# A change to a kernel

A Trainium2 kernel in raw Bass. Each change is traced through the code before it is run; then its result is given, and at the end why.

## The inputs

From the reference program:

~~~python
kernel_name = 'mk_gnn_resnorm_d2_gnn_r32_68e6a0'
~~~

The reference program's inputs, by name, type and shape:

~~~text
x: float32 [3125, 128]
src: int32 [100000]
dst: int32 [100000]
edge_type_8: int32 [100000]
L0_gnn_W: float32 [2, 8, 128, 128]
L0_gnn_att_q: float32 [2, 128, 1]
L0_gnn_att_k: float32 [2, 128, 1]
L0_gnn_bias: float32 [2, 128]
L1_gnn_W1: float32 [128, 256]
L1_gnn_b1: float32 [256]
L1_gnn_g1: float32 [256]
L1_gnn_beta1: float32 [256]
L1_gnn_W2: float32 [256, 128]
L1_gnn_b2: float32 [128]
L1_gnn_g2: float32 [128]
L1_gnn_beta2: float32 [128]
L1_gnn_W3: float32 [128, 128]
L1_gnn_b3: float32 [128]
L1_gnn_g3: float32 [128]
L1_gnn_beta3: float32 [128]
~~~

## The kernel

This version passes the check below. Parts that the changes do not touch are left out, as marked.

~~~python
from collections import namedtuple
from contextlib import ExitStack
import concourse.bass as bass
from concourse import mybir
F32 = mybir.dt.float32
BF16 = mybir.dt.bfloat16
I32 = mybir.dt.int32
ALU = mybir.AluOpType
ACT = mybir.ActivationFunctionType
AX_X = mybir.AxisListType.X
P = 128
EDGE_SPLIT = 125
GROUP = 256
TURN = 8
WINDOW = 8
TILES_PER_GROUP = 3
COUNT_RING = 8
DIGIT_BITS = 4
DIGITS = 2 ** DIGIT_BITS
MASK_UNIT = 2.0 ** 100
NO_MAX = 1e25
FEW = -1e20
ROWS_RELATION = 24
ROWS = 29
LayerSignals = namedtuple("LayerSignals", "wt wts wqk wqks tr hts mm eva evb aip ait aits staged ais xd fd ld no nd pd cd "
                          "td ptd ud ad kd dd oh cm rn")
ConvSignals = namedtuple("ConvSignals", "y ud ev tr trs mm act bn mm2 y2")
def at_least(engine, semaphore, value):
    if isinstance(value, int) and value <= 0:
        return
    engine.wait_ge(semaphore, value)
def gnn_kernel(nc, x, src, dst, edge_type, W, att_q, att_k, bias,
               W1, b1, g1, beta1, W2, b2, g2, beta2, W3, b3, g3, beta3, out):
    N, F = x.shape
    E = src.shape[0]
    L, R = W.shape[0], W.shape[1]
    NB = -(-N // P)
    FULL, REST = N // P, N % P
    NP = NB * P
    NG_NEEDED = (E + NB * (GROUP - 1)) // GROUP
    TURNS = -(-NG_NEEDED // TURN)
    NG = TURNS * TURN
    GC = -(-NG // P)
    SLOTS = GC * P
    EP = E + GROUP
    EC = E // EDGE_SPLIT
    ROW = F + 2
    WPB = P // WINDOW
    WINS = NB * WPB
    TILES = TILES_PER_GROUP * NG
    TC = -(-TILES // P)
    KEYS = WINDOW * NB
    SHIFT = 7
    assert E // P + WINS <= TILES and KEYS <= 256
    NCH = [(o, min(512, NP - o)) for o in range(0, NP, 512)]
    EPS_LN = 1e-5
    EPS_BN = 1e-5
    PASSES = -(-(N - 1).bit_length() // DIGIT_BITS)
    assert F == P and E % EDGE_SPLIT == 0 and L == 2 and R == 8 and NG <= SLOTS
    def dram(name, shape, dt):
        return nc.dram_tensor(name, shape, dt, kind="Internal").ap()
# ... lines 62 to 70 left out
    with ExitStack() as ctx:
        def sb(name, shape, dt=F32):
            return ctx.enter_context(nc.sbuf_tensor(name, shape, dt))
        def sem(name):
            return ctx.enter_context(nc.semaphore(name))
        bank = [ctx.enter_context(nc.psum_tensor(f"bank{i}", [P, 512], F32)) for i in range(8)]
        ident = sb("ident", [P, P])
        ident_b = sb("ident_b", [P, P], BF16)
        ones = sb("ones", [P, P])
# ... lines 80 to 87 left out
        COUNTS_IN = 3 * WPB * KEYS
# ... lines 89 to 113 left out
        earlier = hT[:, EC:EC + P]
# ... lines 115 to 137 left out
        deg = sb("deg", [P, NB + 1])
# ... lines 139 to 143 left out
        tile_num = sb("tile_num", [P, 6, TC])
# ... lines 145 to 152 left out
        WT = sb("WT", [P, 2, F])
# ... lines 154 to 161 left out
        def tile_array(n, dt=F32):
            a = H1_flat[:, n * TC * P:(n + 1) * TC * P]
            return (a.bitcast(dt) if dt != F32 else a).rearrange("p (c e) -> p c e", e=P)
        srcT, dstT, highT = (tile_array(n, I32) for n in range(3))
        keyT, lowT = (tile_array(n) for n in (3, 4))
        placeT = hT[:, 0:TC * P].rearrange("p (c e) -> p c e", e=P)
        validT = hT[:, TC * P:2 * TC * P].rearrange("p (c e) -> p c e", e=P)
        hTs = sb("hTs", [P, 2, P])
        ai = sb("ai", [P, NB, R])
# ... lines 171 to 174 left out
        msg = sb("msg", [P, TURN, 2, ROW])
        erows = sb("erows", [P, 2, TURN // 2 * GROUP], BF16)
        aiS = sb("aiS", [P, 2, P], BF16)
        logit = sb("logit", [P, 2, GROUP])
        prob = sb("prob", [P, 2, GROUP])
        probT = sb("probT", [P, 2, GROUP])
        neg_max = sb("neg_max", [P, 4])
        here = sb("here", [P, 4])
        lift = sb("lift", [P, 2, GROUP])
        neg_old = sb("neg_old", [P, 4])
        shrink = sb("shrink", [P, 4])
        cnt = sb("cnt", [P, 2])
        cjunk = sb("cjunk", [P, GROUP])
        stat = sb("stat", [P, 6, NB])
        bst = sb("bst", [P, 6, 2])
        part_id = sb("part_id", [P, 1])
        s_x, s_dst, s_w, s_par, s_lists = sem("s_x"), sem("s_dst"), sem("s_w"), sem("s_par"), sem("s_lists")
        s_zero, s_pad, s_iota = sem("s_zero"), sem("s_pad"), sem("s_iota")
        s_const, s_below, s_start, s_start_sb = sem("s_const"), sem("s_below"), sem("s_start"), sem("s_start_sb")
        s_next, s_ready, s_load, s_number, s_before, s_place, s_moved = (
            sem(n) for n in ("s_next", "s_ready", "s_load", "s_number", "s_before", "s_place", "s_moved"))
        sort_chain, s_record = sem("sort_chain"), sem("s_record")
        scattered = [sem(f"scattered{i}") for i in range(PASSES)]
        s_offs, s_blk, s_blk_st, s_blk_ld = sem("s_offs"), sem("s_blk"), sem("s_blk_st"), sem("s_blk_ld")
        s_groups, s_rows, s_rows_st = sem("s_groups"), sem("s_rows"), sem("s_rows_st")
        s_fG, s_colT, s_col = sem("s_fG"), sem("s_colT"), sem("s_col")
        s_fresh, s_blkf = sem("s_fresh"), sem("s_blkf")
        dve_chain = sem("dve_chain")
        act_chain = sem("act_chain")
        act_turn, pool_turn, dve_turn = sem("act_turn"), sem("pool_turn"), sem("dve_turn")
        s_out = sem("s_out")
        s_win_deg, s_win_n, s_tiles, s_keep, s_keep_bc = (sem(n) for n in ("s_win_deg", "s_win_n", "s_tiles", "s_keep", "s_keep_bc"))
        s_dest_st, s_dest_ld, s_tile_edges, s_keys, s_keyT = (
            sem(n) for n in ("s_dest_st", "s_dest_ld", "s_tile_edges", "s_keys", "s_keyT"))
# ... lines 209 to 211 left out
        s_h = sem("s_h")
        LS = [LayerSignals(*(None if name in unused else sem(f"L{l}_{name}") for name in LayerSignals._fields)) for l, unused in ((0, ("oh", "cm", "rn")), (1, ("kd", "dd")))]
# ... lines 214 to 216 left out
        CS = ConvSignals(*(sem(f"conv_{name}") for name in ConvSignals._fields))
        QN = len(NCH)
        def conv_before(c):
            return c * NB, c * QN, (c + 1) * QN if c else 0
        block = ctx.enter_context(nc.Block())
        @block.sync
        def _(sp):
# ... lines 224 to 232 left out
            def sort():
                lists = (src_list, dst_list, type_list)
                for n, whole in enumerate(lists):
                    sp.dma_start(plain[:, n, :], whole[0:E, :].rearrange("(p c) o -> p (c o)", p=EDGE_SPLIT)).then_inc(s_load, 16)
                for n in range(PASSES):
                    sp.wait_ge(s_moved, n + 1)
                    sp.dma_start(records, sorted_by[n].rearrange("(p c) n -> p c n", p=EDGE_SPLIT)).then_inc(s_load, 16)
                sp.wait_ge(s_place, PASSES + 1)
                for n, whole in enumerate(lists):
                    sp.dma_start(whole[0:E, :].rearrange("(p c) o -> p (c o)", p=EDGE_SPLIT), plain[:, n, :]).then_inc(s_load, 16)
                sp.wait_ge(s_load, 16 * (PASSES + 6))
# ... lines 244 to 273 left out
            for l in range(L):
# ... lines 275 to 281 left out
                def load_rows(i, h):
                    sp.dma_start(erows[0:ROWS, h, :],
                                 edge_rows[:, bass.ds((i * TURN + h * (TURN // 2)) * GROUP, TURN // 2 * GROUP)]
                                 ).then_inc(er_loaded[h], 16)
# ... lines 286 to 291 left out
                HALF = TILES_PER_GROUP * TURN // 2
                def store_counts(i, h):
                    dests = nc.values_load_multi_w_load_instructions(
                        dest_row[0:1, bass.ds((2 * i + h) * HALF, HALF)], engines=(mybir.EngineType.SP,),
                        min_val=0, max_val=WINS + COUNT_RING - 1,
                        skip_runtime_bounds_check_because="a window, or a spare place by the tile's number")[1]
                    for j in range(HALF):
                        tile = (2 * i + h) * HALF + j
                        k = (h * HALF + j) % COUNT_RING
                        sp.wait_ge(s.rn, tile + 1)
                        sp.dma_start(counts[bass.ds(dests[j], 1), :, :].rearrange("w p k -> (w p) k"),
                                     running[:, k, :]).then_inc(counted[k], 16)
# ... lines 304 to 323 left out
            def load_counts(c, b, k):
                if not isinstance(b, int) or b >= 3:
                    sp.wait_ge(CS.ud, c * NB + b - 2)
                elif c:
                    sp.wait_ge(CS.ud, c * NB)
                sp.dma_start(count_in[:, k, :, :], counts[bass.ds(b * WPB, WPB), :, :].rearrange("w p k -> p w k")
                             ).then_inc(counts_in[k], 16)
            for c in range(3):
# ... lines 332 to 336 left out
                for b in range(NB // 3 * 3, NB):
                    load_counts(c, b, b % 3)
            sp.wait_ge(s_h, L + 1)
            sp.dma_start(out[0:FULL * P, :].rearrange("(b p) f -> p b f", p=P), hN[:, 0:FULL, :]).then_inc(s_out, 16)
            sp.dma_start(out[FULL * P:N, :], hN[0:REST, FULL, :]).then_inc(s_out, 16)
            sp.wait_ge(s_out, 32)
        @block.gpsimd
        def _(pool):
# ... lines 345 to 348 left out
            pool.iota(iota_row[:, :], pattern=[[1, P]], base=0, channel_multiplier=0,
                      allow_small_or_imprecise_dtypes=True).then_inc(s_iota, 1)
            pool.iota(block_minus[:, :], pattern=[[1, NB]], base=-NB, channel_multiplier=0,
                      allow_small_or_imprecise_dtypes=True).then_inc(s_iota, 1)
            pool.iota(group_id[:, :], pattern=[[P, GC]], base=0, channel_multiplier=1,
                      allow_small_or_imprecise_dtypes=True).then_inc(s_iota, 1)
            pool.iota(part_id[:, :], pattern=[[1, 1]], base=0, channel_multiplier=1,
                      allow_small_or_imprecise_dtypes=True).then_inc(s_iota, 1)
            pool.iota(iota_keys[:, :], pattern=[[1, max(WINS, KEYS)]], base=0, channel_multiplier=0,
                      allow_small_or_imprecise_dtypes=True).then_inc(s_iota, 1)
            pool.iota(tile_id[:, :], pattern=[[P, TC]], base=0, channel_multiplier=1,
                      allow_small_or_imprecise_dtypes=True).then_inc(s_iota, 1)
            def move_record(n, j):
                if not isinstance(j, int) or j:
                    pool.wait_ge(scattered[n], 16 * j)
                    pool.sem_inc(pool_turn, 1)
                pool.tensor_copy(place_now[:, :], place_i[:, bass.ds(j, 1)]).then_inc(s_record, 1)
                pool.tensor_copy(record_now[:, :], records[:, bass.ds(j, 1), :].rearrange("p o n -> p (o n)")).then_inc(s_record, 1)
                pool.wait_ge(s_record, 2 * (n * EC + j + 1))
                pool.sem_inc(pool_turn, 1)
                pool.indirect_dma_start(sorted_by[n], bass.IndirectOffsetOnAxis(ap=place_now[:, :], axis=0),
                                        record_now[:, :], None).then_inc(scattered[n], 16)
# ... lines 371 to 381 left out
            for c in range(GC):
                for whole, there in ((src_list, srcG), (dst_list, dstG), (type_list, typG)):
                    pool.indirect_dma_start(there[:, c, :], None, whole,
                                            bass.IndirectOffsetOnAxis(ap=offs_i[:, c:c + 1], axis=0)).then_inc(s_groups, 16)
            def gathers(i, first, done, staged, index, source, width):
                for h in range(2):
                    if not first:
                        pool.wait_ge(done, (i - 1) * TURN + (h + 1) * (TURN // 2))
                        pool.sem_inc(pool_turn, 1)
                    pool.tensor_copy(stage[:, h, :], index[:, bass.ds(i * 2 * TURN + h * TURN, TURN)]).then_inc(staged, 1)
                    pool.wait_ge(staged, i * 2 + h + 1)
                    pool.sem_inc(pool_turn, 1)
# ... lines 394 to 399 left out
            def all_gathers(done, staged, index, source, width):
                gathers(0, True, done, staged, index, source, width)
                with pool.Fori(1, TURNS) as i:
                    gathers(i, False, done, staged, index, source, width)
# ... lines 404 to 419 left out
        def _(dve):
            chain = [0]
            def link(ins):
                chain[0] += 1
                ins.then_inc(dve_chain, 1)
                dve.wait_ge(dve_chain, chain[0])
            dve.wait_ge(s_iota, 6)
# ... lines 427 to 458 left out
            dve.scalar_tensor_tensor(junk, dst_sp, 1.0, dst_next, ALU.mult, ALU.is_gt,
                                     accum_out=below[:, NB + 1:NB + 2]).then_inc(s_below, 1)
            dve.wait_ge(s_start, 1)
            link(dve.tensor_copy(start[:, :], bank[0][:, 0:NB + 2]))
            link(dve.tensor_scalar(unsorted[:, :], start[:, NB + 1:NB + 2], 1.5, None, ALU.is_gt))
            dve.engine_nop().then_inc(s_blk, 1)
            def sort():
                steps = [0]
                def then(ins):
                    steps[0] += 1
                    ins.then_inc(sort_chain, 1)
                    dve.wait_ge(sort_chain, steps[0])
                dve.wait_ge(s_load, 16 * 3)
# ... lines 472 to 475 left out
                for n in range(PASSES):
# ... lines 477 to 483 left out
                    for d in range(DIGITS):
                        then(dve.tensor_scalar(same, digit, float(d), 0.0, ALU.is_equal, ALU.add,
                                               accum_out=number[0:EDGE_SPLIT, 0, d:d + 1]))
                    dve.engine_nop().then_inc(s_number, 1)
                    dve.wait_ge(s_before, n + 1)
                    then(dve.tensor_copy(number[:, 1:3, :], bank[0][:, 0:2 * DIGITS].rearrange("p (i d) -> p i d", i=2)))
# ... lines 490 to 499 left out
                    then(dve.tensor_copy(place_i, place_of))
                    dve.engine_nop().then_inc(s_place, 1)
                dve.wait_ge(s_load, 16 * (3 + PASSES))
                for n in range(3):
                    then(dve.tensor_copy(plain[:, n, :], records[:, :, n]))
                dve.engine_nop().then_inc(s_place, 1)
            with dve.If(dve.value_load(unsorted[0:1, 0:1], min_val=0, max_val=1) == 1):
                sort()
# ... lines 508 to 525 left out
            link(dve.tensor_scalar(blk128[:, :], blk[:, :], float(NB), float(P), ALU.add, ALU.mult))
            dve.engine_nop().then_inc(s_offs, 1)
            dve.engine_nop().then_inc(s_blk, 1)
            dve.wait_ge(s_groups, 16 * 3 * GC)
            link(dve.scalar_tensor_tensor(fG[:, 0, :, :], srcG[:, :, :], float(R), typG[:, :, :], ALU.mult, ALU.add))
            for c in range(GC):
                link(dve.tensor_scalar(fG[:, 1, c, :], dstG[:, c, :], blk128[:, c:c + 1], None, ALU.subtract))
            dve.engine_nop().then_inc(s_fG, 1)
            typ = typG[:, :, :].rearrange("p c e -> p (c e)")
            for r in range(R):
# ... lines 536 to 543 left out
            link(dve.tensor_tensor(rowsG[:, R + 2, :], sqi[:, 0, :], sqi[:, 1, :], ALU.subtract))
            dve.engine_nop().then_inc(s_rows, 1)
            for h in range(2):
                dve.wait_ge(s_colT, h + 1)
                link(dve.tensor_copy(row_col[:, :, h], bank[1 + h][:, 0:SLOTS]))
                dve.engine_nop().then_inc(s_col, 1)
            dve.wait_ge(s_blk_ld, 16)
            link(dve.tensor_copy(blk_bc[0:1, 1:SLOTS + 1], blk_row[:, 0:SLOTS]))
# ... lines 552 to 558 left out
            dve.wait_ge(s_w, 16 * 4 * L)
            def blocks(first, count):
                return nc.values_load_multi_w_load_instructions(
                    blk_row[0:1, bass.ds(first, count)], engines=(mybir.EngineType.DVE,), min_val=0, max_val=NB,
                    skip_runtime_bounds_check_because="a group's block is 0 to NB by its construction")[1]
            def per_block(column):
                return column.unsqueeze(2).to_broadcast([P, NB, F])
            def square_root(n):
                dve.engine_nop().then_inc(sq_req, 1)
                dve.wait_ge(sq_done, n + 1)
            def layer_norm(buf, result, n):
                square = H1[:, 0, :].rearrange("p (b f) -> p b f", f=F)
                link(dve.tensor_reduce(stat[:, 0, :], buf[:, :, :], AX_X, ALU.add))
                link(dve.tensor_scalar(stat[:, 0, :], stat[:, 0, :], 1.0 / F, None, ALU.mult))
                link(dve.tensor_tensor(buf[:, :, :], buf[:, :, :], per_block(stat[:, 0, :]), ALU.subtract))
                link(dve.tensor_tensor(square, buf[:, :, :], buf[:, :, :], ALU.mult))
                link(dve.tensor_reduce(stat[:, 1, :], square, AX_X, ALU.add))
                link(dve.tensor_scalar(stat[:, 1, :], stat[:, 1, :], 1.0 / F, EPS_LN, ALU.mult, ALU.add))
                square_root(n)
                link(dve.reciprocal(stat[:, 2, :], stat[:, 1, :]))
                link(dve.tensor_tensor(result[:, :, :], buf[:, :, :], per_block(stat[:, 2, :]), ALU.mult))
            def tiles_of_windows():
                n_win, start_w, n_tiles, end_t, first_t, off_w, t = (win[:, i, :] for i in range(7))
                one_row = ones[:, 0:1].to_broadcast([P, WINS])
                link(dve.tensor_tensor(win[:, 6, :].rearrange("p (b w) -> p b w", w=WPB),
                                       deg[:, 0:NB].unsqueeze(2).to_broadcast([P, NB, WPB]),
                                       in_window[:, :].unsqueeze(1).to_broadcast([P, NB, WPB]), ALU.mult))
                dve.engine_nop().then_inc(s_win_deg, 1)
                dve.wait_ge(s_win_n, 1)
                link(dve.tensor_copy(n_win, bank[0][:, 0:WINS]))
# ... lines 589 to 598 left out
                for c in range(TC):
                    link(dve.tensor_scalar(t, first_t, tile_id[:, c:c + 1], None, ALU.is_le))
                    link(dve.scalar_tensor_tensor(n_win, end_t, tile_id[:, c:c + 1], t, ALU.is_gt, ALU.mult))
                    for n, (a, scalar, op) in enumerate(((iota_keys[:, 0:WINS], 1.0, ALU.mult), (off_w, tile_num[:, 5, c:c + 1], ALU.add),
                                                         (end_t, 1.0, ALU.mult), (first_t, 1.0, ALU.mult))):
                        link(dve.scalar_tensor_tensor(t, a, scalar, n_win, op, ALU.mult, accum_out=tile_num[:, n, c:c + 1]))
                window, first_edge, end, first, last, _ = (tile_num[:, n, :] for n in range(6))
                link(dve.tensor_scalar(tile_off[:, :], first_edge, float(E), None, ALU.add))
                link(dve.tensor_scalar(last, tile_id[:, :], 1.0, None, ALU.add))
                link(dve.tensor_tensor(last, last, end, ALU.is_equal))
                spare = win[:, 6, 0:TC]
                link(dve.tensor_copy(win_i[:, 0:1], part_id[:, 0:1]))
                link(dve.tensor_single_scalar(win_i[:, 0:1], win_i[:, 0:1], COUNT_RING - 1, ALU.bitwise_and))
                link(dve.tensor_scalar(win[:, 5, 0:1], win_i[:, 0:1], float(WINS), None, ALU.add))
                link(dve.tensor_scalar(spare, window, win[:, 5, 0:1], None, ALU.subtract))
                link(dve.tensor_tensor(spare, spare, last, ALU.mult))
                link(dve.tensor_scalar(tile_dest[:, :], spare, win[:, 5, 0:1], None, ALU.add))
                dve.engine_nop().then_inc(s_tiles, 1)
                link(dve.tensor_tensor(first, first, tile_id[:, :], ALU.not_equal))
                link(dve.tensor_tensor(keyT, ident[:, :].unsqueeze(1).to_broadcast([P, TC, P]),
                                       first.unsqueeze(2).to_broadcast([P, TC, P]), ALU.mult))
                dve.engine_nop().then_inc(s_keep, 1)
                for n in range(-(-TC // 4)):
                    w = min(4, TC - 4 * n) * P
                    dve.wait_ge(s_keep_bc, 1)
                    link(dve.tensor_copy(keep[:, 512 * n:512 * n + w], bank[1 + n][:, 0:w]))
                dve.wait_ge(s_tile_edges, 16 * 2 * TC)
                link(dve.tensor_scalar(window, window, float(WINDOW), None, ALU.mult))
                link(dve.tensor_tensor(placeT, dstT, window.unsqueeze(2).to_broadcast([P, TC, P]), ALU.subtract))
                link(dve.tensor_scalar(validT, placeT, 0.0, float(WINDOW - 1), ALU.max, ALU.min))
                link(dve.tensor_tensor(validT, validT, placeT, ALU.is_equal))
                link(dve.tensor_single_scalar(highT, srcT, SHIFT, ALU.arith_shift_right))
                link(dve.scalar_tensor_tensor(keyT, placeT, float(NB), highT, ALU.mult, ALU.add))
                link(dve.scalar_tensor_tensor(keyT, keyT, 1.0, validT, ALU.add, ALU.mult))
                link(dve.tensor_scalar(keyT, keyT, -1.0, None, ALU.add))
                link(dve.tensor_single_scalar(highT, srcT, P - 1, ALU.bitwise_and))
                link(dve.tensor_copy(lowT, highT))
                dve.engine_nop().then_inc(s_keys, 1)
                dve.wait_ge(s_keyT, 1)
                for n in range(-(-TC // 4)):
                    w = min(4, TC - 4 * n) * P
                    link(dve.tensor_copy(key_col[:, 512 * n:512 * n + w], bank[1 + n][:, 0:w]))
                    link(dve.tensor_copy(low_col[:, 512 * n:512 * n + w], bank[4 + n][:, 0:w]))
            for l in range(L):
                s = LS[l]
                if l:
                    tiles_of_windows()
                link(dve.memset(acc_flat, 0.0))
                link(dve.memset(neg_max[:, :], NO_MAX))
                dve.engine_nop().then_inc(s_h, 1)
                for r in range(R):
                    dve.wait_ge(s.wt, r + 1)
                    if r >= 2:
                        dve.wait_ge(s.wqk, r - 1)
                    dve.tensor_copy(WT[:, r % 2, :], bank[6 + r % 2][:, 0:P]).then_inc(s.wts, 1)
                dve.wait_ge(s.wqk, R)
                dve.tensor_copy(Wqk[:, :, :], bank[5][:, 0:2 * R].rearrange("p (r o) -> p o r", o=2)).then_inc(s.wqks, 1)
                for b in range(NB):
                    dve.wait_ge(s.tr, b + 1)
                    if b >= 2:
                        dve.wait_ge(s.mm, b - 1)
                    dve.tensor_copy(hTs[:, b % 2, :], bank[6 + b % 2][:, 0:P]).then_inc(s.hts, 1)
                    dve.wait_ge(s.mm, b + 1)
                    if b >= 2:
                        dve.wait_ge(rows_stored[l][b % 2], 16 * (b // 2))
                    half = 3 * (b % 2)
                    link(dve.tensor_copy(rows_out[:, b % 2, R // 2:R, 0:F],
                                         bank[half + 1][:, :].rearrange("p (r f) -> p r f", f=F)))
                    link(dve.tensor_copy(rows_out[:, b % 2, :, F + 1], bank[half + 2][:, R:2 * R]))
                    dve.tensor_copy(ai[:, b, :], bank[half + 2][:, 0:R]).then_inc(s.evb, 1)
                dve.wait_ge(s.evb, NB)
                link(dve.tensor_copy(ai_parts[:, :, 0:R], ai[:, :, :]))
                link(dve.tensor_tensor(ai_rest[:, :, :], ai[:, :, :], ai_parts[:, :, 0:R], ALU.subtract))
                link(dve.tensor_copy(ai_parts[:, :, R:2 * R], ai_rest[:, :, :]))
                link(dve.tensor_tensor(ai_rest[:, :, :], ai_rest[:, :, :], ai_parts[:, :, R:2 * R], ALU.subtract))
                dve.tensor_copy(ai_parts[:, :, 2 * R:3 * R], ai_rest[:, :, :]).then_inc(s.aip, 1)
                def accumulate(g, k, b):
                    dve.wait_ge(s.ud, g + 1)
                    dve.wait_ge(s.cd, g + 1)
                    at_least(dve, s.ad, g)
                    dve.scalar_tensor_tensor(acc[:, bass.ds(b, 1), :].rearrange("p o c -> p (o c)"),
                                             acc[:, bass.ds(b, 1), :].rearrange("p o c -> p (o c)"),
                                             shrink[:, k % 4:k % 4 + 1],
                                             bank[4 + k % 2][:, 0:ROW], ALU.mult, ALU.add).then_inc(s.ad, 1)
                def move_probs(g, k):
                    dve.wait_ge(s.td, g + 1)
                    at_least(dve, s.ud, g - 1)
                    dve.tensor_copy(probT[:, k % 2, :], bank[2 + k % 2][:, 0:GROUP]).then_inc(s.ptd, 1)
                def maximum(g, k, b):
                    m, prev = k % 4, (k + 3) % 4
                    dve.wait_ge(s.fd, g + 1)
                    at_least(dve, s.pd, g - 1)
                    if l == 0:
                        at_least(dve, s.kd, g - 1)
                    dve.sem_inc(dve_turn, 1)
                    dve.tensor_tensor_reduce(logit[:, k % 2, :], bank[k % 2][:, 0:GROUP], lift[:, k % 2, :], 1.0, -3e38,
                                             ALU.add, ALU.max, here[:, m:m + 1]).then_inc(s.ld, 1)
                    at_least(dve, s.nd, g)
                    dve.tensor_tensor(neg_old[:, m:m + 1], neg_max[:, prev:prev + 1], fresh[:, bass.ds(g, 1)],
                                      ALU.max).then_inc(s.no, 1)
                    at_least(dve, s.cd, g - 3)
                    dve.wait_ge(s.ld, g + 1)
                    dve.wait_ge(s.no, g + 1)
                    dve.scalar_tensor_tensor(neg_max[:, m:m + 1], here[:, m:m + 1], -1.0, neg_old[:, m:m + 1],
                                             ALU.mult, ALU.min).then_inc(s.nd, 1)
                    if l == 0:
                        at_least(dve, s.dd, g)
                        dve.tensor_scalar(cjunk[:, :], logit[:, k % 2, :], FEW, 0.0, ALU.is_gt, ALU.add,
                                          accum_out=cnt[:, k % 2:k % 2 + 1]).then_inc(s.kd, 1)
                        dve.wait_ge(s.kd, g + 1)
                        dve.tensor_tensor(deg[:, bass.ds(b, 1)], deg[:, bass.ds(b, 1)], cnt[:, k % 2:k % 2 + 1],
                                          ALU.add).then_inc(s.dd, 1)
                def tile_one_hots(g, k, j):
                    t, place = g * TILES_PER_GROUP + j, (k * TILES_PER_GROUP + j) % (2 * TILES_PER_GROUP)
                    at_least(dve, s.cm, t + 1 - 2 * TILES_PER_GROUP)
                    dve.tensor_scalar(oh_low[:, place, :], iota_b[:, 0:P], low_col[:, bass.ds(t, 1)], None,
                                      ALU.is_equal).then_inc(s.oh, 1)
                    dve.tensor_scalar(oh_key[:, place, :], iota_b[:, :], key_col[:, bass.ds(t, 1)], None,
                                      ALU.is_equal).then_inc(s.oh, 1)
                def run_counts(g, k, i, j):
                    t, kt = g * TILES_PER_GROUP + j, k * TILES_PER_GROUP + j
                    dve.wait_ge(s.cm, (g + 1) * TILES_PER_GROUP)
                    at_least(dve, counted[kt % COUNT_RING],
                             16 * (i * (TURN * TILES_PER_GROUP // COUNT_RING) + kt // COUNT_RING))
                    at_least(dve, s.rn, t)
                    dve.scalar_tensor_tensor(running[:, kt % COUNT_RING, :], running[:, (kt - 1) % COUNT_RING, :],
                                             keep[:, bass.ds(t, 1)],
                                             bank[6 + j // 2][:, (j % 2) * KEYS:(j % 2 + 1) * KEYS],
                                             ALU.mult, ALU.add).then_inc(s.rn, 1)
                def turn(i):
                    first = isinstance(i, int)
                    b = [None, None, *blocks(0, TURN)] if first else blocks(i * TURN - 2, TURN + 2)
                    for k in range(TURN):
                        g = i * TURN + k
                        if not first or k >= 2:
                            accumulate(g - 2, (k - 2) % TURN, b[k])
                        if l:
                            for j in range(TILES_PER_GROUP):
                                if not first or k >= 2:
                                    run_counts(g - 2, (k - 2) % TURN, i if k >= 2 else i - 1, j)
                                tile_one_hots(g, k, j)
                        elif not first or k >= 1:
                            move_probs(g - 1, (k - 1) % TURN)
                        maximum(g, k, b[k + 2])
                turn(0)
                with dve.Fori(1, TURNS) as i:
                    turn(i)
                b = blocks(NG - 2, 2)
                accumulate(NG - 2, TURN - 2, b[0])
                if l:
                    for g, k in ((NG - 2, TURN - 2), (NG - 1, TURN - 1)):
                        for j in range(TILES_PER_GROUP):
                            run_counts(g, k, TURNS - 1, j)
                else:
                    move_probs(NG - 1, TURN - 1)
                accumulate(NG - 1, TURN - 1, b[1])
                dve.wait_ge(s.ad, NG)
# ... lines 756 to 759 left out
                link(dve.tensor_scalar(hN[:, :, :], hN[:, :, :], 0.0, None, ALU.max))
            dve.wait_ge(LS[0].dd, NG)
            link(dve.tensor_tensor(hN[:, :, :], hN[:, :, :], xN[:, :, :], ALU.add))
            layer_norm(hN, xN, 0)
# ... lines 764 to 768 left out
            for c in range(3):
                s = CS
                _, chunks, acts = conv_before(c)
                dve.engine_nop().then_inc(s.y, 1)
                halves = 2 if c == 0 else 1
                if c == 0:
# ... lines 775 to 789 left out
                for v in range(halves):
                    link(dve.tensor_scalar(H1[:, v, :], H1[:, v, :], bst[:, 2, v:v + 1],
                                           bn_par[:, 2, col + v:col + v + 1], ALU.mult, ALU.add))
                dve.engine_nop().then_inc(s.bn, 1)
                for q, (o, n) in enumerate(NCH):
                    dve.wait_ge(s.mm2, chunks + q + 1)
# ... lines 796 to 803 left out
            layer_norm(hN, hN, 5)
            dve.engine_nop().then_inc(s_h, 1)
        @block.scalar
        def _(act):
            def blocks(first, count):
                return nc.values_load_multi_w_load_instructions(
                    blk_row[0:1, bass.ds(first, count)], engines=(mybir.EngineType.Activation,), min_val=0, max_val=NB,
                    skip_runtime_bounds_check_because="a group's block is 0 to NB by its construction")[1]
            act.wait_ge(s_const, 1)
            act.wait_ge(s_blk_ld, 16)
            for l in range(L):
# ... lines 815 to 830 left out
                def stage_ai(g, k, b):
                    at_least(act, s.xd, g - 1)
                    act.sem_inc(act_turn, 1)
                    act.activation(aiS[:, k % 2, :], aiT[:, bass.ds(b, 1), :].rearrange("p o d -> p (o d)"),
                                   ACT.Copy).then_inc(s.ais, 1)
                def exps(g, k):
                    m = k % 4
                    act.wait_ge(s.nd, g + 1)
                    at_least(act, s.td, g - 1)
                    act.activation(prob[:, k % 2, :], logit[:, k % 2, :], ACT.Exp, bias=neg_max[:, m:m + 1]).then_inc(s.pd, 1)
                    at_least(act, s.ad, g - 3)
                    act.activation(shrink[:, m:m + 1], neg_old[:, m:m + 1], ACT.Exp, bias=neg_max[:, m:m + 1],
                                   scale=-1.0).then_inc(s.cd, 1)
                def lifts(g, k):
                    act.wait_ge(s.xd, g + 1)
                    at_least(act, s.ld, g - 1)
                    act.activation(lift[:, k % 2, :], bank[k % 2][:, 0:GROUP], ACT.Relu, scale=-0.8).then_inc(s.fd, 1)
                def move_probs(g, k):
                    act.wait_ge(s.td, g + 1)
                    at_least(act, s.ud, g - 1)
                    act.activation(probT[:, k % 2, :], bank[2 + k % 2][:, 0:GROUP], ACT.Copy).then_inc(s.ptd, 1)
                def turn(i):
                    first = isinstance(i, int)
                    b = blocks(i * TURN + 1, TURN)
                    for k in range(TURN):
                        g = i * TURN + k
                        if not first or k >= 1:
                            exps(g - 1, (k - 1) % TURN)
                        stage_ai(g + 1, (k + 1) % TURN, b[k])
                        if l and (not first or k >= 1):
                            move_probs(g - 1, (k - 1) % TURN)
                        lifts(g, k)
# ... lines 863 to 869 left out
            def square_root(n, what):
                act.wait_ge(sq_req, n + 1)
                act.activation(what, what, ACT.Sqrt).then_inc(sq_done, 1)
# ... lines 873 to 875 left out
            for c in range(3):
# ... lines 877 to 880 left out
                def scale_sums(b, k):
                    act.wait_ge(s.ud, done + b + 1)
                    act.sem_inc(act_turn, 1)
                    act.activation(hN[:, bass.ds(b, 1), :].rearrange("p o f -> p (o f)"), bank[k][:, 0:F], ACT.Copy,
                                   scale=dinv[:, bass.ds(b, 1)]).then_inc(s.ev, 1)
                with act.Fori(0, NB // 3) as i:
                    for k in range(3):
# ... lines 888 to 903 left out
        def _(pe):
            pe.wait_ge(s_const, 1)
            pe.wait_ge(s_below, 1)
            pe.matmul(bank[0][:, 0:NB + 2], ones[0:EDGE_SPLIT, :], below[:, :], start=True, stop=True).then_inc(s_start, 1)
            pe.wait_ge(s_blk, 1)
            with pe.If(pe.value_load(unsorted[0:1, 0:1], min_val=0, max_val=1) == 1):
                for n in range(PASSES):
                    pe.wait_ge(s_number, n + 1)
                    pe.matmul(bank[0][:, 0:DIGITS], earlier, number[:, 0, :], start=True, stop=True)
                    pe.matmul(bank[0][:, DIGITS:2 * DIGITS], ones[:, :], number[:, 0, :], start=True, stop=True).then_inc(s_before, 1)
            pe.wait_ge(s_fG, 1)
            for h in range(2):
                for c in range(GC):
                    ins = pe.transpose(bank[1 + h][:, c * P:(c + 1) * P], fG[:, 0, c, h * P:(h + 1) * P], ident[:, :])
                ins.then_inc(s_colT, 1)
            pe.wait_ge(s_blkf, 1)
            pe.matmul(bank[0][:, 0:SLOTS], ones[0:1, :], fresh[0:1, :], start=True, stop=True).then_inc(s_fresh, 1)
            for l in range(L):
                s = LS[l]
                h = xN if l == 0 else hN
                loads = 32 * TURNS * l
                row_loads = 16 * TURNS * l
                if l:
                    pe.wait_ge(s_win_deg, 1)
                    pe.matmul(bank[0][:, 0:WINS], ones[:, :], win[:, 6, :], start=True, stop=True).then_inc(s_win_n, 1)
                    pe.wait_ge(s_keep, 1)
                    for n in range(TC):
                        ins = pe.matmul(bank[1 + n // 4][:, (n % 4) * P:(n % 4 + 1) * P], ones[:, :], keyT[:, n, :],
                                        start=True, stop=True)
                    ins.then_inc(s_keep_bc, 1)
                    pe.wait_ge(s_keys, 1)
                    for n in range(TC):
                        pe.transpose(bank[1 + n // 4][:, (n % 4) * P:(n % 4 + 1) * P], keyT[:, n, :], ident[:, :])
                        ins = pe.transpose(bank[4 + n // 4][:, (n % 4) * P:(n % 4 + 1) * P], lowT[:, n, :], ident[:, :])
                    ins.then_inc(s_keyT, 1)
                pe.wait_ge(s_h, l + 1)
                for r in range(R):
                    if r >= 2:
                        pe.wait_ge(s.wts, r - 1)
                    pe.transpose(bank[6 + r % 2][:, 0:P], Wsb[:, l, r, :], ident[:, :]).then_inc(s.wt, 1)
                    pe.wait_ge(s.wts, r + 1)
                    pe.matmul(bank[5][:, 2 * r:2 * r + 2], WT[:, r % 2, :], qk[:, l, :], start=True, stop=True).then_inc(s.wqk, 1)
                def transpose_block(b):
                    if b >= 2:
                        pe.wait_ge(s.hts, b - 1)
                    pe.transpose(bank[6 + b % 2][:, 0:P], h[:, b, :], ident[:, :]).then_inc(s.tr, 1)
                transpose_block(0)
                pe.wait_ge(s.wqks, 1)
                for b in range(NB):
# ... lines 953 to 959 left out
                    for j in range(2):
                        pe.matmul(bank[half + j][:, :], hTs[:, b % 2, :],
                                  Wsb[:, l, j * (R // 2):(j + 1) * (R // 2), :].rearrange("p r f -> p (r f)"), start=True, stop=True)
                    pe.matmul(bank[half + 2][:, 0:2 * R], hTs[:, b % 2, :], Wqk[:, :, :].rearrange("p o r -> p (o r)"),
                              start=True, stop=True).then_inc(s.mm, 1)
                pe.wait_ge(s.aip, 1)
                pe.wait_ge(s.eva, NB)
                for b in range(NB):
                    there = bank[b // 8][0:ROWS_RELATION, :].bitcast(BF16)
                    ins = pe.transpose(there[:, (b % 8) * P:(b % 8 + 1) * P], ai_parts[:, b, :], ident_b[:, :])
                ins.then_inc(s.ait, 1)
                pe.wait_ge(s.aits, -(-NB // 8))
                def logits(g, k, i):
                    hb = k // (TURN // 2)
                    pe.wait_ge(s.ais, g + 1)
                    at_least(pe, s.ld, g - 1)
                    pe.wait_ge(er_loaded[hb], row_loads + 16 * (i + 1))
                    there = bank[k % 2]
                    cols = erows[:, hb, (k % (TURN // 2)) * GROUP:(k % (TURN // 2) + 1) * GROUP]
                    pe.matmul(there[:, 0:GROUP], mask_w[:, :], cols, start=True, stop=False)
                    pe.matmul(there[:, 0:GROUP], aiS[:, k % 2, :], cols, start=False, stop=False)
                    pe.wait_ge(gathered[k], loads + 32 * (i + 1))
                    for t in range(2):
                        ins = pe.matmul(there[:, t * P:(t + 1) * P], msg[:, k, t, F + 1:F + 2].to_broadcast([P, P]), ident[:, :],
                                        start=False, stop=(t == 1))
                    ins.then_inc(s.xd, 1)
                def turn_probs(g, k):
                    pe.wait_ge(s.pd, g + 1)
                    at_least(pe, s.ptd, g - 1)
                    for t in range(2):
                        ins = pe.transpose(bank[2 + k % 2][:, t * P:(t + 1) * P], prob[:, k % 2, t * P:(t + 1) * P], ident[:, :])
                    ins.then_inc(s.td, 1)
                def sums(g, k):
                    pe.wait_ge(s.ptd, g + 1)
                    at_least(pe, s.ad, g - 1)
                    for t in range(2):
                        ins = pe.matmul(bank[4 + k % 2][:, 0:ROW], probT[:, k % 2, t * P:(t + 1) * P], msg[:, k, t, :],
                                        start=(t == 0), stop=(t == 1))
                    ins.then_inc(s.ud, 1)
                def count_edges(g, k):
                    at_least(pe, s.rn, g * TILES_PER_GROUP)
                    for j in range(TILES_PER_GROUP):
                        place = (k * TILES_PER_GROUP + j) % (2 * TILES_PER_GROUP)
                        pe.wait_ge(s.oh, 2 * (g * TILES_PER_GROUP + j + 1))
                        pe.matmul(bank[6 + j // 2][:, (j % 2) * KEYS:(j % 2 + 1) * KEYS], oh_low[:, place, :],
                                  oh_key[:, place, :], start=True, stop=True).then_inc(s.cm, 1)
                def turn(i):
                    first = isinstance(i, int)
                    for k in range(TURN):
                        g = i * TURN + k
                        logits(g, k, i)
                        if not first or k >= 2:
                            sums(g - 2, (k - 2) % TURN)
                        if l and (not first or k >= 2):
                            count_edges(g - 2, (k - 2) % TURN)
                        if not first or k >= 1:
                            turn_probs(g - 1, (k - 1) % TURN)
# ... lines 1017 to 1026 left out
            for c in range(3):
# ... lines 1028 to 1031 left out
                def block_sums(b, k, turn):
                    at_least(pe, s.ev, done + b - 2)
                    pe.wait_ge(counts_in[k], 16 * (c * (NB // 3 + (k < NB % 3)) + turn + 1))
                    for j in range(NB):
                        pe.matmul(bank[k][:, 0:F], by_source_block[:, k, :, j], work[:, j, :],
                                  start=(j == 0), stop=False)
                    pe.matmul(bank[k][:, 0:F], ident[:, :], work[:, bass.ds(b, 1), :].rearrange("p o f -> p (o f)"),
                              start=False, stop=True).then_inc(s.ud, 1)
                for k in range(3):
                    block_sums(k, k, 0)
# ... lines 1042 to 1047 left out
                for q, (o, n) in enumerate(NCH):
                    if q >= 2:
                        pe.wait_ge(s.trs if c == 0 else s.act, acts + q - 1)
                    for j in range(n // P):
                        ins = pe.transpose(bank[q % 2][:, j * P:(j + 1) * P], hN[:, o // P + j, :], ident[:, :])
                    ins.then_inc(s.tr, 1)
                if c == 0:
                    pe.wait_ge(s.trs, len(NCH))
                    for m, (v, (o, n)) in enumerate((v, ch) for v in range(2) for ch in NCH):
                        if m >= 4:
                            pe.wait_ge(s.act, m - 3)
                        pe.matmul(bank[2 + m % 4][:, 0:n], W1sb[:, v * P:(v + 1) * P], hT[:, o:o + n],
                                  start=True, stop=True).then_inc(s.mm, 1)
                pe.wait_ge(s.bn, c + 1)
                for q, (o, n) in enumerate(NCH):
                    if q >= 2:
                        pe.wait_ge(s.y2, chunks + q - 1)
                    for j in range(n // P):
# ... lines 1066 to 1072 left out
                        else:
                            ins = pe.transpose(there, H1[:, 0, nodes], ident[:, :])
                    ins.then_inc(s.mm2, 1)
_INS = ["x", "src", "dst", "edge_type_8", "L0_gnn_W", "L0_gnn_att_q", "L0_gnn_att_k", "L0_gnn_bias",
        "L1_gnn_W1", "L1_gnn_b1", "L1_gnn_g1", "L1_gnn_beta1", "L1_gnn_W2", "L1_gnn_b2", "L1_gnn_g2", "L1_gnn_beta2",
        "L1_gnn_W3", "L1_gnn_b3", "L1_gnn_g3", "L1_gnn_beta3"]
def kernel(**inputs):
# ... lines 1080 to 1085 left out
    for name in _INS:
        a = _np.ascontiguousarray(inputs[name])
        arrays[f"in_{name}_dram"] = a
        args.append(nc.dram_tensor(f"in_{name}_dram", a.shape, _mybir.dt.from_np(a.dtype), kind="ExternalInput").ap())
    out = nc.dram_tensor("out_0_dram", inputs["x"].shape, _mybir.dt.float32, kind="ExternalOutput").ap()
# ... lines 1091 to 1094 left out
~~~

## The check

Each version is built for the chip and then run in the instruction-level simulator with its race detector on. The run must end, and the outputs must be finite and agree with the reference within bounds. A version can fail by a data race, a semaphore race, a deadlock, NaN or inf, wrong values, a read of memory that it has not written, or a refusal by the build. The simulator fills memory that was never written with NaN and refuses most reads of bytes that still belong to an earlier tile. The race detector takes semaphore waits and drains, with what follows from them, as order. Queue order serves between TensorE's matmuls and transposes, except in the row-tile case below; on another engine it does not order a compute instruction's write after an earlier compute instruction's read, whatever the distance. It also counts as data races, when nothing orders them, two engines on one PSUM bank and 32-partition quadrant, reads included; two matmuls from different row tiles of one tiling mode into one bank and quadrant; and two Pool instructions in which different Q7 cores both read or both write the same 16 partitions, the cores being counted from each operand's start partition. A wait on an engine's compute instruction covers its earlier compute instructions. Most reads of SBUF or PSUM bytes last written under another tensor's name are refused, padding included.

## Change 1, to the kernel above

~~~diff
--- before.py
+++ after.py
@@ -184,7 +184,7 @@
         neg_old = sb("neg_old", [P, 4])
         shrink = sb("shrink", [P, 4])
         cnt = sb("cnt", [P, 2])
-        cjunk = sb("cjunk", [P, GROUP])
+        cjunk = sb("cjunk", [P, 2, GROUP])
         stat = sb("stat", [P, 6, NB])
         bst = sb("bst", [P, 6, 2])
         part_id = sb("part_id", [P, 1])
@@ -618,6 +618,8 @@
                 link(dve.tensor_tensor(keyT, ident[:, :].unsqueeze(1).to_broadcast([P, TC, P]),
                                        first.unsqueeze(2).to_broadcast([P, TC, P]), ALU.mult))
                 dve.engine_nop().then_inc(s_keep, 1)
+            def keys_of_tiles():
+                window = tile_num[:, 0, :]
                 for n in range(-(-TC // 4)):
                     w = min(4, TC - 4 * n) * P
                     dve.wait_ge(s_keep_bc, 1)
@@ -639,13 +641,14 @@
                     w = min(4, TC - 4 * n) * P
                     link(dve.tensor_copy(key_col[:, 512 * n:512 * n + w], bank[1 + n][:, 0:w]))
                     link(dve.tensor_copy(low_col[:, 512 * n:512 * n + w], bank[4 + n][:, 0:w]))
+                dve.engine_nop().then_inc(s_keys, 1)
             for l in range(L):
                 s = LS[l]
+                dve.engine_nop().then_inc(s_h, 1)
                 if l:
                     tiles_of_windows()
                 link(dve.memset(acc_flat, 0.0))
                 link(dve.memset(neg_max[:, :], NO_MAX))
-                dve.engine_nop().then_inc(s_h, 1)
                 for r in range(R):
                     dve.wait_ge(s.wt, r + 1)
                     if r >= 2:
@@ -653,11 +656,15 @@
                     dve.tensor_copy(WT[:, r % 2, :], bank[6 + r % 2][:, 0:P]).then_inc(s.wts, 1)
                 dve.wait_ge(s.wqk, R)
                 dve.tensor_copy(Wqk[:, :, :], bank[5][:, 0:2 * R].rearrange("p (r o) -> p o r", o=2)).then_inc(s.wqks, 1)
-                for b in range(NB):
+                def move_block(b):
                     dve.wait_ge(s.tr, b + 1)
                     if b >= 2:
                         dve.wait_ge(s.mm, b - 1)
                     dve.tensor_copy(hTs[:, b % 2, :], bank[6 + b % 2][:, 0:P]).then_inc(s.hts, 1)
+                move_block(0)
+                for b in range(NB):
+                    if b + 1 < NB:
+                        move_block(b + 1)
                     dve.wait_ge(s.mm, b + 1)
                     if b >= 2:
                         dve.wait_ge(rows_stored[l][b % 2], 16 * (b // 2))
@@ -672,6 +679,8 @@
                 link(dve.tensor_copy(ai_parts[:, :, R:2 * R], ai_rest[:, :, :]))
                 link(dve.tensor_tensor(ai_rest[:, :, :], ai_rest[:, :, :], ai_parts[:, :, R:2 * R], ALU.subtract))
                 dve.tensor_copy(ai_parts[:, :, 2 * R:3 * R], ai_rest[:, :, :]).then_inc(s.aip, 1)
+                if l:
+                    keys_of_tiles()
                 def accumulate(g, k, b):
                     dve.wait_ge(s.ud, g + 1)
                     dve.wait_ge(s.cd, g + 1)
@@ -684,7 +693,7 @@
                     dve.wait_ge(s.td, g + 1)
                     at_least(dve, s.ud, g - 1)
                     dve.tensor_copy(probT[:, k % 2, :], bank[2 + k % 2][:, 0:GROUP]).then_inc(s.ptd, 1)
-                def maximum(g, k, b):
+                def maximum(g, k):
                     m, prev = k % 4, (k + 3) % 4
                     dve.wait_ge(s.fd, g + 1)
                     at_least(dve, s.pd, g - 1)
@@ -696,18 +705,23 @@
                     at_least(dve, s.nd, g)
                     dve.tensor_tensor(neg_old[:, m:m + 1], neg_max[:, prev:prev + 1], fresh[:, bass.ds(g, 1)],
                                       ALU.max).then_inc(s.no, 1)
+                def new_maximum(g, k):
+                    m = k % 4
                     at_least(dve, s.cd, g - 3)
                     dve.wait_ge(s.ld, g + 1)
                     dve.wait_ge(s.no, g + 1)
                     dve.scalar_tensor_tensor(neg_max[:, m:m + 1], here[:, m:m + 1], -1.0, neg_old[:, m:m + 1],
                                              ALU.mult, ALU.min).then_inc(s.nd, 1)
-                    if l == 0:
-                        at_least(dve, s.dd, g)
-                        dve.tensor_scalar(cjunk[:, :], logit[:, k % 2, :], FEW, 0.0, ALU.is_gt, ALU.add,
-                                          accum_out=cnt[:, k % 2:k % 2 + 1]).then_inc(s.kd, 1)
-                        dve.wait_ge(s.kd, g + 1)
-                        dve.tensor_tensor(deg[:, bass.ds(b, 1)], deg[:, bass.ds(b, 1)], cnt[:, k % 2:k % 2 + 1],
-                                          ALU.add).then_inc(s.dd, 1)
+                def count_group(g, k):
+                    dve.wait_ge(s.ld, g + 1)
+                    at_least(dve, s.dd, g - 1)
+                    dve.tensor_scalar(cjunk[:, k % 2, :], logit[:, k % 2, :], FEW, 0.0, ALU.is_gt, ALU.add,
+                                      accum_out=cnt[:, k % 2:k % 2 + 1]).then_inc(s.kd, 1)
+                def add_degrees(g, k, b):
+                    dve.wait_ge(s.kd, g + 1)
+                    at_least(dve, s.dd, g)
+                    dve.tensor_tensor(deg[:, bass.ds(b, 1)], deg[:, bass.ds(b, 1)], cnt[:, k % 2:k % 2 + 1],
+                                      ALU.add).then_inc(s.dd, 1)
                 def tile_one_hots(g, k, j):
                     t, place = g * TILES_PER_GROUP + j, (k * TILES_PER_GROUP + j) % (2 * TILES_PER_GROUP)
                     at_least(dve, s.cm, t + 1 - 2 * TILES_PER_GROUP)
@@ -734,12 +748,20 @@
                             accumulate(g - 2, (k - 2) % TURN, b[k])
                         if l:
                             for j in range(TILES_PER_GROUP):
+                                if j == TILES_PER_GROUP - 1:
+                                    maximum(g, k)
                                 if not first or k >= 2:
                                     run_counts(g - 2, (k - 2) % TURN, i if k >= 2 else i - 1, j)
+                                if j == TILES_PER_GROUP - 1:
+                                    new_maximum(g, k)
                                 tile_one_hots(g, k, j)
-                        elif not first or k >= 1:
-                            move_probs(g - 1, (k - 1) % TURN)
-                        maximum(g, k, b[k + 2])
+                        else:
+                            if not first or k >= 1:
+                                move_probs(g - 1, (k - 1) % TURN)
+                            maximum(g, k)
+                            count_group(g, k)
+                            new_maximum(g, k)
+                            add_degrees(g, k, b[k + 2])
                 turn(0)
                 with dve.Fori(1, TURNS) as i:
                     turn(i)
@@ -926,16 +948,6 @@
                 if l:
                     pe.wait_ge(s_win_deg, 1)
                     pe.matmul(bank[0][:, 0:WINS], ones[:, :], win[:, 6, :], start=True, stop=True).then_inc(s_win_n, 1)
-                    pe.wait_ge(s_keep, 1)
-                    for n in range(TC):
-                        ins = pe.matmul(bank[1 + n // 4][:, (n % 4) * P:(n % 4 + 1) * P], ones[:, :], keyT[:, n, :],
-                                        start=True, stop=True)
-                    ins.then_inc(s_keep_bc, 1)
-                    pe.wait_ge(s_keys, 1)
-                    for n in range(TC):
-                        pe.transpose(bank[1 + n // 4][:, (n % 4) * P:(n % 4 + 1) * P], keyT[:, n, :], ident[:, :])
-                        ins = pe.transpose(bank[4 + n // 4][:, (n % 4) * P:(n % 4 + 1) * P], lowT[:, n, :], ident[:, :])
-                    ins.then_inc(s_keyT, 1)
                 pe.wait_ge(s_h, l + 1)
                 for r in range(R):
                     if r >= 2:
@@ -969,6 +981,18 @@
                     ins = pe.transpose(there[:, (b % 8) * P:(b % 8 + 1) * P], ai_parts[:, b, :], ident_b[:, :])
                 ins.then_inc(s.ait, 1)
                 pe.wait_ge(s.aits, -(-NB // 8))
+                if l:
+                    pe.wait_ge(s_keep, 1)
+                    for n in range(TC):
+                        ins = pe.matmul(bank[1 + n // 4][:, (n % 4) * P:(n % 4 + 1) * P], ones[:, :], keyT[:, n, :],
+                                        start=True, stop=True)
+                    ins.then_inc(s_keep_bc, 1)
+                    pe.wait_ge(s_keys, 1)
+                    for n in range(TC):
+                        pe.transpose(bank[1 + n // 4][:, (n % 4) * P:(n % 4 + 1) * P], keyT[:, n, :], ident[:, :])
+                        ins = pe.transpose(bank[4 + n // 4][:, (n % 4) * P:(n % 4 + 1) * P], lowT[:, n, :], ident[:, :])
+                    ins.then_inc(s_keyT, 1)
+                    pe.wait_ge(s_keys, 2)
                 def logits(g, k, i):
                     hb = k // (TURN // 2)
                     pe.wait_ge(s.ais, g + 1)
~~~

### Trace

1. Hunks in order.
 - `cjunk` becomes `[P, 2, GROUP]`, 1 KiB more per partition.
 - `tiles_of_windows` is cut after the `s_keep` increment. Its tail becomes `keys_of_tiles`, which touches keyT, placeT, validT, `keep`, `key_col`, `low_col` and banks 1 to 6, and ends in a second `s_keys` increment.
 - The `s_h` increment moves ahead of `tiles_of_windows` and the memsets.
 - The hTs copy becomes `move_block`, one block ahead (banks 6/7, `s.tr`, `s.mm`, `s.hts`).
 - `keys_of_tiles()` runs after `s.aip`.
 - `maximum` splits into `maximum`, `new_maximum`, `count_group` and `add_degrees`.
 - `turn` gets a new order.
 - On PE the keep matmuls and key transposes move after the `s.aits` wait, followed by `pe.wait_ge(s_keys, 2)`.

2. `cjunk`. The visible writer is `cjunk[:, k % 2, :]`, shape [P, 256], matching `logit[:, k % 2, :]`. The SBUF total cannot be formed because declarations are left out; growth is 1 KiB.

3. `s_h` early. For l=1 the preceding DVE instruction is the linked `hN` max, so hN is complete when the nop fires. Can PE then meet DVE in a bank? PE first needs `s_win_deg` and writes bank 0, and DVE reads that bank after `s_win_n`. PE next passes `s_h` >= 2, transposes Wsb into bank 6, and stops at `pe.wait_ge(s.wts, r + 1)`, which DVE meets only after all of `tiles_of_windows`. Bank 0 is next written by the block matmuls, behind `pe.wait_ge(s.wqks, 1)`, which also follows the linked `n_win` copy. Bank 6's earlier readers precede `dve.wait_ge(s.ad, NG)` of layer 0. Does PE need the memsets? `acc` is read by `accumulate` on DVE, and `neg_max` is read on ACT after `s.nd`. The passing code had PE read hN after the memset of acc, so those two cannot share bytes. Other waiters on `s_h` may sit in left-out lines.

4. `move_block`. DVE: move 0 (tr>=1, hts=1); b=0: move 1 (tr>=2, hts=2), then mm>=1; b=1: move 2 waits tr>=3 and mm>=1, then mm>=2. Slot 0 of hTs was read by matmul 0, and mm>=1 covers that. In general move b+1 waits mm>=b, which covers block b-1, the earlier user of that slot. PE's `transpose_block(b+1)` waits hts>=b, so bank 6+(b+1)%2 has been copied out. Deadlock? DVE needs tr b+2 before evacuating block b. The PE loop head, 953 to 959, is left out. Whether transpose b+1 is issued before or after mm b, it needs hts b, given by move b-1; mm b needs move b and evacuations up to b-1 at most, all already past. At b=NB-1 no move is made, and the total is NB increments. No cycle shows.

5. Moved PE block. Removed from the front: waits `s_keep`, `s_keys` 1. Both return later. Banks: PE writes 1+n//4 after `s.aip` 1 (DVE has finished reading banks 1, 2, 4, 5, 6, 7, since `wait_ge(s.evb, NB)` precedes it), `s.eva` NB (ACT's reads of half banks), and `s.aits` at its full count (ACT's reads of the ai transposes). DVE copies to `keep` after `s_keep_bc`, linked. The key transposes into the same banks wait `s_keys` 1, issued after those copies. The last copies, `key_col` and `low_col`, are linked, then `s_keys` becomes 2, and `logits` writes banks 0/1 only after that. Both `s_keys` increments come from DVE in order, with `wait_ge(s_keyT, 1)` between them, so the wait for 1 cannot be met by the second increment.

6. keyT lifetime. `tiles_of_windows` writes ident*first, PE reads it before `s_keep_bc`, and `keys_of_tiles` overwrites it after that. Between them now lie the layer preparations. Do `rows_out`, `ai_parts`, `ai_rest` or `aiT` share bytes with H1 or hT? Their declarations are left out; the printed neighbours `hTs` and `ai` are own tensors. `window` is rebound from `tile_num[:, 0, :]`. The other names (srcT, dstT, `highT`) are outer ones. The gathers that raise `s_tile_edges` depend on Pool lines left out; they were needed earlier before, and are needed later now, so that wait gains no new dependency.

7. Layer 0 loop. At g, `maximum` waits pd>=g-1 and kd>=g-1, so logit slot g%2 is free of ACT's and `count_group`'s reads for g-2. `here[m]`, last read by `new_maximum(g-4)`: pd>=g-1 means exp(g-2) finished, itself behind nd>=g-1. `neg_old[m]`, read by ACT's shrink for g-4: exp(g-2) comes after it on ACT, and a wait covers earlier instructions. `count_group` waits ld>=g+1 for its input and dd>=g-1, which covers add(g-2), the reader of `cnt[:, g%2]`; kd>=g-1 covers the cjunk slot. `add_degrees` waits kd>=g+1 and dd>=g. Try g=0: kd -1, dd -1 and dd 0 are skipped, while ld>=1 and kd>=1 remain. g=2: kd>=1, dd>=1. The last g gives dd=NG, matching the later wait. `new_maximum` keeps cd, ld and no waits, so the ACT bias is ordered. ACT and DVE both reading logit is no conflict in SBUF.

8. deg reaching `tiles_of_windows`: the final add precedes the last accumulate on DVE, and `wait_ge(s.ad, NG)` covers it.

9. Layer 1 order at g: accumulate(g-2), counts j=0,1 with one-hots, `maximum(g)`, counts j=2, `new_maximum(g)`, one-hots j=2. Could `maximum(g)` await something now issued after it? It needs fd g+1. ACT's lifts(g) follows `move_probs(g-1)`, needing td g, which PE issues after logits(g), sums(g-2) and count_edges(g-2). count_edges(g-2) needs rn>=3(g-2), finished in DVE trip g-1, and oh for g-2, finished in trip g-2. turn_probs(g-1) needs pd g, hence nd g, from trip g-1. sums(g-2) needs ptd g-1 and ad g-3, both past. Nothing from the tail of trip g is required.

10. SP's part: the last tile of a half, g', is counted in trip g'+2, now after `maximum(g'+2)`, which needs logits(g'+2) and the next erows half. The old code already needed it: `run_counts(g')` waits cm of g', which PE issues after logits(g'+2). No new SP cycle through rows. The ring wait `counted` needs only the tile eight back, whose rn is past.

11. Banks 6/7: count_edges(g-1) waits rn>=3(g-1), including the delayed j=2 read. One-hot places: cm>=t-5 precedes each write. With k=0,1 in the first turn run_counts is skipped, yet `maximum` and `new_maximum` run at j=2 outside that condition. The last turn's remaining counts are unchanged, giving rn its full total.

12. Weighing. No fault closes on the printed lines. The riskiest new access is PE writing banks 1 to 6 for keep and keys after the layer preparation; the `s.aip`, `s.eva`, `s.aits` waits before it and `pe.wait_ge(s_keys, 2)` after it close it. What remains is aliasing of H1/hT in left-out declarations, unseen waiters on `s_h`, and 1 KiB of space. The forecast is a pass.

Verdict before the run: it passes the check (chance of passing: 82 in 100).

### Result

The version passed the check.

## Why change 1 passed

A near version failed with a data race:

~~~text
PsumBankConflict: PSUM bank conflict (core 0): DVE READ(bank1) and the earlier PE WRITE(bank1) both use PSUM bank 1, partitions 0-31, and nothing orders them: the earlier instruction is PE instruction #3659 and engine DVE is only synchronized with PE instructions through #3651.
Prior Instruction I-7345 :  PE Matmult out=[dt.float32@bank1_set+128:[[512, 128], [1, 128]]] in=[dt.float32@ident_set:[[128, 128], [1, 128]], dt.float32@msg_set+519:[[2080, 128], [0, 128]]] start_tensor_calc=False stop_tensor_calc=True tile_size=(128, 128) tile_position=(0, 0)  update:S[L1_xd]++1
[cut]
~~~

From that version to this one:

~~~diff
--- before.py
+++ after.py
@@ -642,4 +642,5 @@
                     link(dve.tensor_copy(key_col[:, 512 * n:512 * n + w], bank[1 + n][:, 0:w]))
                     link(dve.tensor_copy(low_col[:, 512 * n:512 * n + w], bank[4 + n][:, 0:w]))
+                dve.engine_nop().then_inc(s_keys, 1)
             for l in range(L):
                 s = LS[l]
@@ -992,4 +993,5 @@
                         ins = pe.transpose(bank[4 + n // 4][:, (n % 4) * P:(n % 4 + 1) * P], lowT[:, n, :], ident[:, :])
                     ins.then_inc(s_keyT, 1)
+                    pe.wait_ge(s_keys, 2)
                 def logits(g, k, i):
                     hb = k // (TURN // 2)
~~~

The weakest point is the handover from the moved key transposes to the group loop. PE writes them into banks from 1 and 4, and DVE copies them to `key_col` and `low_col`. `logits` then writes `bank[k % 2]`, and bank 1 is one of them. `pe.wait_ge(s_keys, 2)`, fed by the `engine_nop` after the linked copies, puts those reads before the first `logits` matmul.

The near version lacks exactly that pair. Its message names a PE matmul on bank 1 at +128 that updates `L1_xd` and reads `msg_set+519`. With `ROW` = 130, k = 1 and t = 1, that offset is 260 + 130 + 129 = 519, so it is the last matmul of `logits(1)`. It is #3659, eight after #3651, and two `logits` calls of four matmuls make eight. So #3651 is likely the last key transpose, and the DVE read likely the `key_col` copy from bank 1, for which `s_keyT` ordered only the transposes. The old code needed no second signal: PE waited at `pe.wait_ge(s_h, l + 1)` right after the key transposes, and DVE raised `s_h` only after the linked copies of `tiles_of_windows`.

The deciding rule, in the message and in the Trainium skill's page on PSUM, is that two engines must be ordered on one bank and quadrant, reads included.

The trace in hindsight. The forecast was right. Step 5 decided it: the last copies are linked, then `s_keys` becomes 2, and `logits` writes banks 0/1 only after that; the near version's message confirms that this order is needed. Steps 2, 3, 4 and 6 rested partly on left-out lines: the space total, other waiters on `s_h`, the PE loop head, and possible sharing of H1 or hT bytes. The pass settles those doubts for this check; whether it holds on a chip is not run.

To carry over. When a PSUM phase is moved next to another phase that reuses its banks, check that the writer of the next phase waits for the last copy out, since a semaphore that starts the copies does not cover their end.
